# A change to a kernel

A Trainium2 kernel in Tile for eight cores. Each change is traced through the code before it is run; then its result is given, and at the end why.

## The inputs

From the reference program:

~~~python
kernel_name = 'mk_flamingo_gated_d1_seqx_r8_43b7f8'
~~~

The reference program's inputs, by name, type and shape, before any split over the cores:

~~~text
x: bfloat16 [32, 100, 128]
ctx_512: bfloat16 [32, 1444, 64]
g_xattn: bfloat16 [1]
g_ffn: bfloat16 [1]
L0_xattn_Wq: bfloat16 [128, 128]
L0_xattn_Wkv: bfloat16 [256, 64]
L0_xattn_Wo: bfloat16 [128, 128]
L0_ffn_wqkv: bfloat16 [24, 128]
L0_ffn_w1: bfloat16 [8, 704, 128]
L0_ffn_w2: bfloat16 [8, 128, 352]
~~~

## The kernel

This version passes the check below.

~~~python
import contextlib
import concourse.bass as bass
import concourse.tile as tile
from concourse import mybir
from concourse.masks import make_identity
DT = mybir.dt
AF = mybir.ActivationFunctionType
ALU = mybir.AluOpType
AX = mybir.AxisListType
ET = mybir.EngineType
BF, F16, F32, F32R, I32 = DT.bfloat16, DT.float16, DT.float32, DT.float32r, DT.int32
NB, NQ, NK, D, L = 4, 100, 1444, 128, 64
NH, HD = 16, 8
E, F = 8, 352
SHIFT = 8.0
SCALE = HD ** -0.5
CORES = ("core_a", "core_b", "hbm")
KMAP = {}
for _s in range(6):
    for _p in range(2):
        KMAP[2 * _s + _p] = (_s if _p == 0 else 4 + _s) if _s < 4 else (8 + (_s - 4) if _p == 0 else 10 + (_s - 4))
def input_shard_spec():
    return {"x": (CORES, None, None), "ctx_512": (CORES, None, None)}
def kernel(tc, ins, outs):
    nc = tc.nc
    out = outs[0]
    x, ctx = ins["x"], ins["ctx_512"]
    V, G, A, T = nc.vector, nc.gpsimd, nc.scalar, nc.tensor
    with (
        tc.sbuf_pool(name="const", bufs=1) as cp,
        tc.sbuf_pool(name="work", bufs=2) as wp,
        tc.sbuf_pool(name="pbuf", bufs=4) as pb,
        tc.tile_pool(name="dram", bufs=1, space=bass.MemoryType.DRAM) as dp,
        contextlib.ExitStack() as stack,
        tc.manual_schedule(engines={ET.PE, ET.Activation, ET.DVE, ET.Pool, ET.SP}),
    ):
        pools = {}
        turn = [0]
        def ring(dtype=F32):
            turn[0] += 1
            return pools["m"].tile([128, 2, 512 if dtype == F32 else 1024], dtype, name="sc", tag=f"sc{turn[0] % 3}", bufs=1)
        def misc_tile(dtype=F32):
            return pools["m"].tile([128, 512 if dtype == F32 else 1024], dtype, name="misc", tag="misc", bufs=1)
        x_sb = cp.tile([NQ, NB, D], BF, name="x_sb")
        zz = cp.tile([128, NB, 12, L], BF, name="zz")
        wq_sb = cp.tile([128, D], BF, name="wq_sb")
        wk_sb = cp.tile([128, 2, L], BF, name="wk_sb")
        wo_sb = cp.tile([128, D], BF, name="wo_sb")
        wg_sb = cp.tile([24, D], BF, name="wg_sb")
        w1T = cp.tile([128, 2, E * F], BF, name="w1T")
        w2_sb = cp.tile([128, E, F], BF, name="w2_sb")
        g2 = cp.tile([128, 2], BF, name="g2")
        wrm = cp.tile([128, 512], BF, name="wrm")
        V.memset(wrm[:], 0.0)
        G.memset(zz[:, :, 11, :], 0.0)
        nc.sync.dma_start(out=x_sb[:, 0, :], in_=x[0, :, :])
        nc.sync.dma_start(out=zz[:, 0, 0:11, :], in_=ctx[0, 0:1408, :].rearrange("(p c) l -> p c l", p=128))
        nc.sync.dma_start(out=wk_sb[:], in_=ins["L0_xattn_Wkv"][:, :].rearrange("(a p) l -> p a l", a=2))
        nc.sync.dma_start(out=wq_sb[:], in_=ins["L0_xattn_Wq"][:, :])
        for par in range(2):
            nc.sync.dma_start(out=zz[64 * par : 64 * par + 36, par::2, 11, :], in_=ctx[par::2, 1408:1444, :].rearrange("b p l -> p b l"))
        nc.sync.dma_start(out=x_sb[:, 1:4, :], in_=x[1:4, :, :].rearrange("b t d -> t b d"))
        nc.sync.dma_start(out=zz[:, 1:4, 0:11, :], in_=ctx[1:4, 0:1408, :].rearrange("b (p c) l -> p b c l", p=128))
        nc.sync.dma_start(out=wo_sb[:], in_=ins["L0_xattn_Wo"][:, :])
        nc.sync.dma_start(out=wg_sb[:], in_=ins["L0_ffn_wqkv"][:, :])
        nc.sync.dma_start(out=g2[:, 0:1], in_=ins["g_xattn"][:].partition_broadcast(128))
        nc.sync.dma_start(out=g2[:, 1:2], in_=ins["g_ffn"][:].partition_broadcast(128))
        nc.sync.dma_start(out=w2_sb[:], in_=ins["L0_ffn_w2"][:, :, :].rearrange("e h f -> h e f"))
        w1d = dp.tile([2, E * F, D], BF, name="w1d")
        for a in range(2):
            nc.sync.dma_start(out=w1d[a].rearrange("(e f) h -> e f h", e=E), in_=ins["L0_ffn_w1"][:, a * F : (a + 1) * F, :])
        for a in range(2):
            nc.sync.dma_start_transpose(w1T[:, a : a + 1, :], w1d[a])
        idf = cp.tile([128, 128], F32, name="idf")
        idb = cp.tile([128, 128], BF, name="idb")
        hmask = cp.tile([128, 4], F32, name="hmask")
        nshift = cp.tile([128, 1], F32, name="nshift")
        nhalf = cp.tile([128, 4], F32, name="nhalf")
        tri = cp.tile([128, 8, 8], F32, name="tri")
        th = cp.tile([128, 2], F32, name="th")
        V.memset(nshift[:], 1.0)
        A.activation(th[:, 0:1], nshift[:], AF.Sqrt)
        make_identity(nc, idf[:])
        V.tensor_copy(idb[:], idf[:])
        V.tensor_reduce(hmask[:], idf[:].rearrange("p (g j d) -> p j g d", g=4, j=4), axis=AX.XY, op=ALU.add)
        V.memset(nhalf[:], -0.5)
        st = cp.tile([NQ, NB, 6], F32, name="st")
        mv = cp.tile([NQ, NB, 2], F32, name="mv")
        ve = cp.tile([NQ, NB], F32, name="ve")
        rs = cp.tile([NQ, NB], F32, name="rs")
        xn = cp.tile([NQ, NB, D], F32, name="xn")
        def rsqrt(dst, v, var, w):
            G.tensor_scalar(v, var, 1e-5, None, op0=ALU.add)
            G.tensor_tensor(dst, v, nhalf[0:NQ, 0:w], op=ALU.pow)
        def ln1_stats(b0, b1):
            for b in range(b0, b1):
                V.bn_stats(st[:, b, :], x_sb[:, b, :])
            for b in range(b0, b1):
                V.bn_aggr(mv[:, b, :], st[:, b, :])
            if b0 == 0:
                A.activation(ve[:, 0:1], mv[:, 0, 1:2], AF.Sqrt, bias=1e-5)
                A.activation(th[:, 0:1], nshift[:], AF.Exp)
                V.reciprocal(rs[:, 0:1], ve[:, 0:1])
            else:
                rsqrt(rs[:, b0:b1], ve[:, b0:b1], mv[:, b0:b1, 1], b1 - b0)
        def ln1_norm(b0, b1):
            for b in range(b0, b1):
                V.tensor_scalar(xn[:, b, :], x_sb[:, b, :], mv[:, b, 0:1], rs[:, b : b + 1], op0=ALU.subtract, op1=ALU.mult)
        def ln1(b0, b1):
            ln1_stats(b0, b1)
            ln1_norm(b0, b1)
        wqT = cp.tile([128, 128], F32, name="wqT")
        woT = cp.tile([128, 128], F32, name="woT")
        wgT = cp.tile([128, 24], F32, name="wgT")
        wkT = cp.tile([128, 128], BF, name="wkT")
        wvT = cp.tile([128, 128], BF, name="wvT")
        kt = [cp.tile([128, 12, 128], F32R, name=f"kt{b}") for b in range(NB)]
        zt = [cp.tile([128, 6, 128], BF, name=f"zt{b}") for b in range(NB)]
        vp = [cp.tile([128, 2, 6, 4, 40], F16, name=f"vp{b}") for b in range(NB)]
        for b in range(NB):
            G.memset(vp[b][:, :, :, :, 16:24], 1.0)
        xnT = cp.tile([128, NB * NQ], F32, name="xnT")
        qm = cp.tile([128, NB, 4, NQ], F32R, name="qm")
        H = (slice(0, 64), slice(64, 128))
        def zt_mm(b, m, s0=0, s1=6):
            for s in range(s0, s1):
                T.transpose(m[:, s * 128 : (s + 1) * 128], zz[:, b, 2 * s : 2 * s + 2, :].rearrange("p a l -> p (a l)"), idb[:])
        def zt_cp(b, m, E2, s0=0, s1=6):
            E2(zt[b][:, s0:s1, :].rearrange("p s k -> p (s k)"), m[:, s0 * 128 : s1 * 128])
        def k_mm(b, s0, s1, banks, o=0):
            for par in range(2):
                T.matmul(banks[par][:, o : o + 128 * (s1 - s0)], wkT[H[par], :], zt[b][H[par], s0:s1, :], start=True, stop=True)
        def v_mm(b, s0, s1, banks, o=0):
            for s in range(s0, s1):
                for par in range(2):
                    T.matmul(banks[par][:, o + 128 * (s - s0) : o + 128 * (s - s0 + 1)], zt[b][H[par], s, :], wvT[H[par], :], start=True, stop=True)
        def k_cp(b, s0, s1, src, E2, par=None):
            n = s1 - s0
            k0 = 0 if s0 == 0 else 8
            if par is None:
                E2(kt[b][:, k0 : k0 + 2 * n, :].rearrange("p (a c) k -> p a (c k)", a=2), src)
            else:
                E2(kt[b][:, k0 + par * n : k0 + (par + 1) * n, :].rearrange("p c k -> p (c k)"), src)
        def v_cp(b, s0, s1, src, E2):
            for lo, d in ((0, 0), (16, 24)):
                E2(
                    vp[b][:, :, s0:s1, :, d : d + 16].rearrange("p a s g m -> p a (s g) m"),
                    src.rearrange("p a (x m) -> p a x m", m=32)[:, :, :, lo : lo + 16],
                )
        def kv_mm(b, i):
            t = ring()
            bk = (t[:, 0, :], t[:, 1, :])
            if i == 1:
                k_mm(b, 0, 4, bk)
            elif i == 2:
                k_mm(b, 4, 6, bk)
                v_mm(b, 4, 6, bk, 256)
            else:
                v_mm(b, 0, 4, bk)
            return t
        def kv_cp(b, i, t):
            c = V.tensor_copy
            if i == 1:
                k_cp(b, 0, 4, t[:], c)
            elif i == 2:
                k_cp(b, 4, 6, t[:, :, 0:256], c)
                v_cp(b, 4, 6, t[:, :, 256:512], c)
            else:
                v_cp(b, 0, 4, t[:], c)
        def s_mm(b, c, h, ps=None):
            ps = ring() if ps is None else ps
            for gg in range(2):
                g = 2 * h + gg
                r = slice(32 * g, 32 * g + 32)
                if c < 11:
                    T.matmul(ps[:, gg, 0:400], kt[b][r, KMAP[c], :], qm[r, b, :, :].rearrange("p j q -> p (j q)"), start=True, stop=True)
                else:
                    for par in range(2):
                        T.matmul(ps[H[par], gg, 0:400], kt[b + par][r, KMAP[11], H[par]], qm[r, b + par, :, :].rearrange("p j q -> p (j q)"), start=True, stop=True)
            return ps
        def s_act(p, h, ps):
            A.activation(p[:, 2 * h : 2 * h + 2, :], ps[:, :, 0:400], AF.Exp, bias=-SHIFT, scale=SCALE)
        def av(os, b, c, p, first, last):
            r0, r1 = (0, 128) if c < 11 else (64 * (b % 2), 64 * (b % 2) + 36)
            for w, (lo, hi, c0) in enumerate(((300, 400, 8), (0, 300, 0))):
                for g in range(4):
                    T.matmul(os[32 * g : 32 * g + 32, lo:hi], vp[b][r0:r1, c % 2, c // 2, g, c0 : c0 + 32], p[r0:r1, g, lo:hi], start=first and w == 0, stop=last, skip_group_check=True)
        w2T = cp.tile([128, 22, 128], BF, name="w2T")
        def small_weights():
            A.activation(th[:], g2[:], AF.Tanh)
            mt = misc_tile(BF)
            T.transpose(mt[:, 0:128], wo_sb[:], idb[:])
            T.transpose(mt[:, 128:152], wg_sb[:], idb[0:24, 0:24])
            V.tensor_scalar(woT[:], mt[:, 0:128], th[:, 0:1], None, op0=ALU.mult)
            V.tensor_copy(wgT[:], mt[:, 128:152])
            G.memset(tri[:], 1.0)
            G.affine_select(out=tri[:], in_=tri[:], pattern=[[1, 8], [-1, 8]], compare_op=ALU.is_gt, fill=0.0, base=0, channel_multiplier=0)
            yield
        def w2_steps():
            for n0 in range(0, 22, 5):
                n1 = min(n0 + 5, 22)
                mt = misc_tile(BF)
                for c in range(n0, n1):
                    T.transpose(mt[:, 128 * (c - n0) : 128 * (c - n0) + 128], w2_sb[:].rearrange("p e f -> p (e f)")[:, c::22], idb[:])
                V.tensor_copy(w2T[:, n0:n1, :].rearrange("p c h -> p (c h)"), mt[:, 0 : (n1 - n0) * 128])
                yield
        x1s = cp.tile([NQ, NB, D], F32, name="x1s")
        xn2b = cp.tile([128, NB, NQ], BF, name="xn2b")
        gateB = cp.tile([128, NB, NQ], BF, name="gateB")
        gsc = cp.tile([NQ, NB], F32, name="gsc")
        res = [cp.tile([128, 2 if i == 0 else 1, D], BF, name=f"res{i}") for i in range(3)]
        for r in res:
            G.memset(r[96:128, :, :], 0.0)
        every = [cp.tile([128, 8, 2 if i == 0 else 1, D], BF, name=f"every{i}") for i in range(3)]
        RES = {0: (0, 0), 1: (0, 1), 2: (1, 0), 3: (2, 0)}
        late_act, now_act, ready3 = [], [], []
        def exp_tanh(dst, src, shape, name):
            t = wp.tile(shape, F32, name=name + "t")
            d = wp.tile(shape, F32, name=name + "d")
            A.activation(t[:], src, AF.Tanh, scale=0.5)
            V.tensor_scalar(d[:], t[:], -1.0, 1.0, op0=ALU.mult, op1=ALU.add)
            V.reciprocal(d[:], d[:])
            V.scalar_tensor_tensor(dst, t[:], 1.0, d[:], op0=ALU.add, op1=ALU.mult)
        late_act, now_act, ready3 = [], [], []
        def post(os, b, tail):
            ps = misc_tile
            osb = wp.tile([128, 400], F32, name="osb")
            V.tensor_copy(osb[:], os[:, 0:400])
            yield
            ot = ps()
            for j in range(4):
                T.transpose(ot[0:NQ, 128 * j : 128 * j + 128], osb[:, NQ * j : NQ * j + NQ], idf[:])
            otv = ot[0:NQ, :].rearrange("p (j g r) -> p j g r", j=4, g=4)
            r = wp.tile([NQ, 4, 4], F32, name="rcp")
            V.reciprocal(r[:, 0:3, :], otv[:, 0:3, :, 16])
            V.reciprocal(r[:, 3, :], otv[:, 3, :, 8])
            on = wp.tile([NQ, 4, 4, 8], F32, name="on")
            for j in range(4):
                o0 = (0, 8, 24, 24)[j]
                V.tensor_tensor(on[:, :, j, :], otv[:, j, :, o0 : o0 + 8], r[:, j, :].unsqueeze(2).to_broadcast([NQ, 4, 8]), op=ALU.mult)
            yield
            mt = ps()
            T.transpose(mt[:, 0:NQ], on[:].rearrange("p g j d -> p (g j d)"), idf[0:NQ, 0:NQ])
            onT = wp.tile([128, NQ], F32, name="onT")
            V.tensor_copy(onT[:], mt[:, 0:NQ])
            yield
            ma = ps()
            T.matmul(ma[0:NQ, 0:128], onT[:], woT[:], start=True, stop=True)
            x1 = x1s[:, b, :]
            V.tensor_tensor(x1, ma[0:NQ, 0:128], x_sb[:, b, :], op=ALU.add)
            st2 = wp.tile([NQ, 6], F32, name="st2")
            mv2 = wp.tile([NQ, 2], F32, name="mv2")
            rs2 = wp.tile([NQ, 1], F32, name="rs2")
            ve2 = wp.tile([NQ, 1], F32, name="ve2")
            V.bn_stats(st2[:], x1)
            V.bn_aggr(mv2[:], st2[:])
            rsqrt(rs2[:], ve2[:], mv2[:, 1:2], 1)
            yield
            xn2 = wp.tile([NQ, D], F32, name="xn2")
            V.tensor_scalar(xn2[:], x1, mv2[:, 0:1], rs2[:], op0=ALU.subtract, op1=ALU.mult)
            yield
            mx = ps()
            T.transpose(mx[:, 0:NQ], xn2[:], idf[0:NQ, 0:NQ])
            xn2T = wp.tile([128, NQ], F32, name="xn2T")
            V.tensor_copy(xn2T[:], mx[:, 0:NQ])
            if tail:
                V.tensor_copy(xn2b[:, b, :], mx[:, 0:NQ])
            else:
                G.tensor_copy(xn2b[:, b, :], xn2T[:])
            if tail:
                ready3.append(1)
            yield
            if not tail:
                yield
            mg = ps()
            T.matmul(mg[0:NQ, 0:24], xn2T[:], wgT[:], start=True, stop=True)
            qkv = wp.tile([NQ, 24], F32, name="qkv")
            V.tensor_copy(qkv[:], mg[0:NQ, 0:24])
            S3 = [NQ, 8, 8]
            pr = wp.tile(S3, F32, name="g_pr")
            mx8 = wp.tile([NQ, 8], F32, name="g_mx")
            V.tensor_tensor(pr[:], qkv[:, 0:8].unsqueeze(2).to_broadcast(S3), qkv[:, 8:16].unsqueeze(1).to_broadcast(S3), op=ALU.mult)
            V.tensor_reduce(mx8[:], pr[:], axis=AX.X, op=ALU.max)
            V.tensor_tensor(pr[:], pr[:], mx8[:].unsqueeze(2).to_broadcast(S3), op=ALU.subtract)
            ex = wp.tile([NQ, 2, 8, 8], F32, name="g_ex")
            if tail:
                yield
                exp_tanh(ex[:, 0, :, :], pr[:], S3, "g_ex")
                yield
            else:
                late_act.append(lambda: A.activation(ex[:, 0, :, :], pr[:], AF.Exp))
                yield
                yield
            nd = wp.tile([NQ, 2, 8], F32, name="g_nd")
            rd = wp.tile([NQ, 8], F32, name="g_rd")
            lg = wp.tile([NQ, 8], F32, name="g_lg")
            V.tensor_tensor(ex[:, 1, :, :], ex[:, 0, :, :], qkv[:, 16:24].unsqueeze(1).to_broadcast(S3), op=ALU.mult)
            V.tensor_reduce(nd[:], ex[:], axis=AX.X, op=ALU.add)
            V.reciprocal(rd[:], nd[:, 0, :])
            if tail:
                yield
            V.tensor_tensor(lg[:], nd[:, 1, :], rd[:], op=ALU.mult)
            m1 = wp.tile([NQ, 1], F32, name="g_m1")
            V.tensor_reduce(m1[:], lg[:], axis=AX.X, op=ALU.max, negate=True)
            el = wp.tile([NQ, 8], F32, name="g_el")
            if tail:
                lm = wp.tile([NQ, 8], F32, name="g_lm")
                V.tensor_scalar(lm[:], lg[:], m1[:], None, op0=ALU.add)
                yield
            else:
                late_act.append(lambda: A.activation(el[:], lg[:], AF.Exp, bias=m1[:]))
                yield
            gab = wp.tile([NQ, 8, 2, 8], F32, name="g_ab")
            num = wp.tile([NQ, 8], F32, name="g_num")
            other = lg[:].unsqueeze(1).to_broadcast(S3)
            own = lg[:].unsqueeze(2).to_broadcast(S3)
            V.tensor_tensor(gab[:, :, 1, :], other, own, op=ALU.is_equal)
            V.tensor_tensor(gab[:, :, 0, :], other, own, op=ALU.is_gt)
            V.tensor_tensor(gab[:, :, 1, :], gab[:, :, 1, :], tri[0:NQ], op=ALU.mult)
            V.tensor_reduce(num[:], gab[:], axis=AX.XY, op=ALU.add)
            if tail:
                yield
                exp_tanh(el[:], lm[:], [NQ, 8], "g_el")
            yield
            gr = wp.tile([NQ, 8, 16], F32, name="g_r")
            S16 = [NQ, 8, 16]
            V.scalar_tensor_tensor(gr[:], num[:].unsqueeze(2).to_broadcast(S16), 2.0, el[:].unsqueeze(2).to_broadcast(S16), op0=ALU.is_lt, op1=ALU.mult)
            yield
            mr = ps()
            T.transpose(mr[:, 0:NQ], gr[:].rearrange("p e i -> p (e i)"), idf[0:NQ, 0:NQ])
            V.tensor_copy(gateB[:, b, :], mr[:, 0:NQ])
            gs = wp.tile([NQ, 1], F32, name="g_s")
            V.tensor_reduce(gs[:], gr[:, :, 0], axis=AX.X, op=ALU.add)
            V.reciprocal(gs[:], gs[:])
            V.tensor_tensor(gsc[:, b : b + 1], gs[:], th[0:NQ, 1:2], op=ALU.mult)
            gated.add(b)
            todo, late[:] = late[:], []
            for a in todo:
                f_gate(*a)
            yield
        FC = [(0, 5), (5, 10), (10, 14), (14, 18), (18, 22)]
        hgs = {}
        def f_mm(b, k, warm=0):
            c0, c1 = FC[k]
            pf = ring()
            if warm:
                T.matmul(pf[:, 0, 0:warm], wrm[:, 0:128], wrm[:, 0:warm], start=True, stop=True)
            for a in range(2):
                for c in range(c0, c1):
                    T.matmul(pf[:, a, (c - c0) * NQ : (c - c0 + 1) * NQ], w1T[:, a, c::22], xn2b[:, b, :], start=True, stop=True)
            return pf
        def f_tanh(b, k, pf):
            n = (FC[k][1] - FC[k][0]) * NQ
            t = wp.tile([128, 5 * NQ], BF, name="f_t")
            A.activation(t[:, 0:n], pf[:, 0, 0:n], AF.Tanh, scale=0.5)
            return t
        def f_act(b, k, pf, t, tail=False):
            c0, c1 = FC[k]
            n = (c1 - c0) * NQ
            if k == 0:
                hgs[b] = wp.tile([128, 22, NQ], BF, name="hg", bufs=4)
            u = wp.tile([128, 5 * NQ], BF, name="f_u")
            h = hgs[b][:, c0:c1, :]
            if tail:
                gsb = wp.tile([128, 5 * NQ], BF, name="f_g")
                A.copy(gsb[:, 0:n], pf[:, 1, 0:n])
                gin = gsb[:, 0:n]
            else:
                gin = pf[:, 1, 0:n]
            V.scalar_tensor_tensor(u[:, 0:n], t[:, 0:n], 1.0, pf[:, 0, 0:n], op0=ALU.add, op1=ALU.mult)
            V.tensor_tensor(h.rearrange("p a q -> p (a q)"), u[:, 0:n], gin, op=ALU.mult)
        gated, late = set(), []
        def f_gate(b, k, E2):
            if b not in gated:
                late.append((b, k, E2))
                return
            c0, c1 = FC[k]
            E2.tensor_tensor(hgs[b][:, c0:c1, :], hgs[b][:, c0:c1, :], gateB[:, b, :].unsqueeze(1).to_broadcast([128, c1 - c0, NQ]), op=ALU.mult)
        def w2_mm(b, py, c0, c1):
            for c in range(c0, c1):
                T.matmul(py[0:NQ, 0:128], hgs[b][:, c, :], w2T[:, c, :], start=c == 0, stop=c == 21)
        def f_out(b, py):
            i, s = RES[b]
            V.scalar_tensor_tensor(res[i][0:NQ, s, :], py[0:NQ, 0:128], gsc[:, b : b + 1], x1s[:, b, :], op0=ALU.mult, op1=ALU.add)
        def f_second(b):
            py = misc_tile()
            w2_mm(b, py, 0, 22)
            f_out(b, py)
            yield
        def send(i):
            n = every[i].shape[2] * D
            ev = every[i][:].rearrange("p r b d -> p r (b d)")
            with tc.collective(replica_groups=[list(range(8))], shared_outs=[ev], sems=1) as cc:
                (recv,) = cc.sems
                inc = cc.remote_dma_broadcast_einops(ev, res[i][:].rearrange("p b d -> p (b d)"), remote_sem=recv, repeat="R p f -> S p R f")
                cc.wait_inc(recv, inc, acquire=[ev])
            b0, b1 = ((0, 2), (2, 3), (3, 4))[i]
            for b in range(b0, b1):
                o = out[:, :, :].rearrange("(r b) t d -> b t r d", b=NB)[b]
                for hf in range(2):
                    (nc.sync if hf else (A if i == 2 else nc.sync)).dma_start(out=o[:, 4 * hf : 4 * hf + 4, :], in_=every[i][0:NQ, 4 * hf : 4 * hf + 4, b - b0, :])
        pools["m"] = stack.enter_context(tc.psum_pool(name="ps", bufs=1))
        def spin(t, *ws):
            for w in ws:
                T.matmul(t[:, 0:w], wrm[:, 0:128], wrm[:, 0:w], start=False, stop=False, skip_group_check=True)
        turn[0] = 1
        s0 = ring()
        V.memset(s0[:, 0, :], 0.0)
        turn[0] = 0
        spin(s0[:, 0, :], *[512] * 6)
        tz = ring(BF)[:, 0, :]
        tw = pools["m"].tile([128, 1024], BF, name="os", bufs=1)
        ln1(0, 1)
        zt_mm(0, tz)
        zt_cp(0, tz, V.tensor_copy)
        for i in range(2):
            for par in range(2):
                T.transpose(tw[H[par], 128 * i : 128 * i + 128], wk_sb[:, i, :], idb[:])
        T.transpose(tw[:, 256:384], wq_sb[:], idb[:])
        spin(s0[:, 0, :], 256)
        tx = misc_tile()
        T.transpose(tx[:, 0:NQ], xn[:, 0, :], idf[0:NQ, 0:NQ])
        V.tensor_copy(wkT[:], tw[:, 0:128])
        A.copy(wqT[:], tw[:, 256:384])
        V.tensor_copy(xnT[:, 0:NQ], tx[:, 0:NQ])
        turn[0] = 2
        tk = ring()
        k_mm(0, 0, 4, (tk[:, 0, :], tk[:, 1, :]))
        tp = misc_tile()
        T.matmul(tp[:, 0:NQ], wqT[:], xnT[:, 0:NQ], start=True, stop=True)
        k_cp(0, 0, 4, tk[:, 0, :], A.copy, 0)
        V.tensor_tensor(qm[:, 0, :, :], tp[:, 0:NQ].unsqueeze(1).to_broadcast([128, 4, NQ]), hmask[:].unsqueeze(2).to_broadcast([128, 4, NQ]), op=ALU.mult)
        A.copy(wvT[:], tw[:, 128:256])
        k_cp(0, 0, 4, tk[:, 1, :], V.tensor_copy, 1)
        spin(s0[:, 0, :], 512, 512, 256)
        left = {}
        oss = {}
        def seq(*gens):
            for g in gens:
                yield from g
        def rest_q():
            ln1_stats(1, 4)
            yield
            yield from z_step(1)
            ln1_norm(1, 4)
            yield
            yield from z_step(2)
            mx = misc_tile()
            for b in range(1, NB):
                T.transpose(mx[:, (b - 1) * NQ : b * NQ], xn[:, b, :], idf[0:NQ, 0:NQ])
            V.tensor_copy(xnT[:, NQ : NB * NQ], mx[:, 0 : 3 * NQ])
            yield
            for b in range(1, NB):
                mq = misc_tile()
                T.matmul(mq[:, 0:NQ], wqT[:], xnT[:, b * NQ : (b + 1) * NQ], start=True, stop=True)
                V.tensor_tensor(qm[:, b, :, :], mq[:, 0:NQ].unsqueeze(1).to_broadcast([128, 4, NQ]), hmask[:].unsqueeze(2).to_broadcast([128, 4, NQ]), op=ALU.mult)
                yield
        def z_step(b):
            m = misc_tile(BF)
            zt_mm(b, m)
            zt_cp(b, m, V.tensor_copy)
            yield
        SS = [(b, c) for b in range(NB) for c in range(12 if b % 2 == 0 else 11)]
        XX = {0: ("K", 0, 3)}
        for n, u in zip([3, 5, 7, 9, 11, 13, 15, 17, 18, 20], [("K", 0, 2)] + [("K", b, i) for b, i in ((1, 1), (1, 3), (1, 2), (2, 1), (3, 1), (3, 2), (3, 3), (2, 3), (2, 2))]):
            XX[n] = u
        FN = []
        for n, u in zip(FN, [("F", b, i) for b in (0, 1, 2) for i in range(5)]):
            XX[n] = u
        N = len(SS)
        state = {}
        gens = [seq(rest_q(), small_weights(), z_step(3), w2_steps())]
        posts, fsec = [], []
        def pop(gens):
            while gens:
                try:
                    next(gens[0])
                    return True
                except StopIteration:
                    gens.pop(0)
            return False
        def pop_posts():
            live = False
            for g in list(posts):
                try:
                    next(g)
                    live = True
                except StopIteration:
                    posts.remove(g)
            return live
        def mm(n, h):
            if n < N:
                state[n, h] = s_mm(*SS[n], h)
        turn[0] = 2
        state[0, 0] = s_mm(*SS[0], 0, s0)
        mm(0, 1)
        pend = []
        oss[0] = pools["m"].tile([128, 512], F32, name="os", bufs=1)
        def finish(last=False):
            while pend:
                if pend[0][1] == 0 and pend[0][0] > 0 and len(pend) == 1 and not last:
                    break
                finish1(*pend.pop(0))
        def finish1(b, c, p):
            if c == 0 and b > 0:
                oss[b] = pools["m"].tile([128, 512], F32, name="os", bufs=1)
            if c < 11:
                av(oss[b], b, c, p, c == 0, False)
            else:
                left[b] = left[b + 1] = p
            if c == (11 if b % 2 == 0 else 10):
                av(oss[b], b, 11, left[b], False, True)
                if b < NB - 1:
                    gp = post(oss[b], b, False)
                    next(gp)
                    posts.append(gp)
        for n in range(N):
            b, c = SS[n]
            X = XX.get(n)
            p = cp.tile([128, 4, 4 * NQ], F16, name=f"pl{b}") if c == 11 else pb.tile([128, 4, 4 * NQ], F16, name="p")
            if X is not None:
                xt = kv_mm(X[1], X[2])
            if pend:
                finish()
            sp = oss[SS[n - 1][0]][:] if n and 0 < SS[n - 1][1] < 10 else None
            mm(n + 1, 0)
            mm(n + 1, 1)
            if n == 0:
                spin(oss[0][:], 400, 400, 400)
            elif X is None and sp is not None:
                spin(sp, 512)
            elif sp is not None:
                spin(sp, 200)
            if X is not None:
                kv_cp(X[1], X[2], xt)
            pop_posts() or pop(gens)
            if n % 12 in (5, 7, 8, 10) and posts:
                pop(gens)
            s_act(p, 0, state.pop((n, 0)))
            s_act(p, 1, state.pop((n, 1)))
            while now_act:
                now_act.pop(0)()
            now_act[:], late_act[:] = late_act[:], []
            pend.append((b, c, p))
        finish(True)
        units = [(b, k) for b in range(NB) for k in range(5)]
        tiles, lag = [], []
        nu = [0]
        def f_ahead(most=3):
            while len(tiles) < most and nu[0] + len(tiles) < len(units):
                b, k = units[nu[0] + len(tiles)]
                if b == 3 and not ready3:
                    return
                tiles.append(f_mm(b, k))
        def f_next():
            if not tiles:
                return False
            b, k = units[nu[0]]
            pf = tiles.pop(0)
            c0, c1 = FC[k]
            n = (c1 - c0) * NQ
            if k == 0:
                hgs[b] = wp.tile([128, 22, NQ], BF, name="hg", bufs=4)
            s = wp.tile([128, 5 * NQ], BF, name="f_t", bufs=4)
            A.activation(s[:, 0:n], pf[:, 0, 0:n], AF.Silu)
            gin = pf[:, 1, 0:n]
            if nu[0] % 4:
                gsb = wp.tile([128, 5 * NQ], BF, name="f_g", bufs=4)
                A.copy(gsb[:, 0:n], gin)
                gin = gsb[:, 0:n]
            E2 = G if nu[0] in (0, 1, 2, 5, 6, 8, 9, 11, 12, 14, 18, 19) else V
            def elementwise():
                V.tensor_tensor(hgs[b][:, c0:c1, :].rearrange("p a q -> p (a q)"), s[:, 0:n], gin, op=ALU.mult)
                f_gate(b, k, E2)
            lag.append(elementwise)
            if len(lag) > 1 or nu[0] == len(units) - 1:
                lag.pop(0)()
            if nu[0] == len(units) - 1:
                lag.pop(0)()
            nu[0] += 1
            return True
        pys = {}
        def second_mm(b):
            pys[b] = misc_tile() if b == 3 else pools["m"].tile([128, 512], F32, name="os", bufs=1)
            w2_mm(b, pys[b], 0, 22)
        todo2 = []
        def later(i):
            while todo2 and todo2[0][0] <= i:
                todo2.pop(0)[1]()
        def out2(b):
            f_out(b, pys.pop(b))
            if b == 1:
                send(0)
            elif b == 2:
                send(1)
        def burn(k):
            t = misc_tile()
            for _ in range(k):
                T.matmul(t[:], wrm[:, 0:128], wrm[:], start=True, stop=True)
        gp = post(oss[3], 3, True)
        next(gp)
        pop_posts()
        f_ahead(1)
        alive, it = True, 0
        while alive or tiles or nu[0] < len(units):
            for rep_ in range(2 if it > 5 else 1):
                u = nu[0]
                if f_next() and u % 5 == 4 and u < 15:
                    todo2.append((it + (3 if it < 6 else 2), lambda b=u // 5: second_mm(b)))
                    todo2.append((it + (4 if it < 6 else 3), lambda b=u // 5: out2(b)))
                if rep_ == 0 and it > 5:
                    f_ahead(2)
            if alive:
                alive = next(gp, "end") != "end"
            later(it)
            f_ahead()
            if nu[0] > 13 and alive:
                burn(3)
            it += 1
        later(999)
        second_mm(3)
        f_out(3, pys.pop(3))
        send(2)
~~~

## The check

Each version is built for the chip and then run in the instruction-level simulator with its race detector on. The run must end, and the outputs must be finite and agree with the reference within bounds. A version can fail by a data race, a semaphore race, a deadlock, NaN or inf, wrong values, a read of memory that it has not written, or a refusal by the build. The simulator fills memory that was never written with NaN and refuses most reads of bytes that still belong to an earlier tile. Tile gives a tile its slot at its first write; tiles of one tag take their slots in the order in which the code first writes them, while other ready work may be reordered; a deadlock over slots is found when the kernel is built.

## Change 1, to the kernel above

~~~diff
--- before.py
+++ after.py
@@ -12,7 +12,8 @@
 NB, NQ, NK, D, L = 4, 100, 1444, 128, 64
 NH, HD = 16, 8
 E, F = 8, 352
-SHIFT = 8.0
+SHIFT = 9.0
+SUM_MIN, SUM_MAX = 0.004, 1e9
 SCALE = HD ** -0.5
 CORES = ("core_a", "core_b", "hbm")
 KMAP = {}
@@ -115,6 +116,8 @@
         wkT = cp.tile([128, 128], BF, name="wkT")
         wvT = cp.tile([128, 128], BF, name="wvT")
         kt = [cp.tile([128, 12, 128], F32R, name=f"kt{b}") for b in range(NB)]
+        ones = cp.tile([128, 2], BF, name="ones")
+        V.memset(ones[:], 1.0)
         zt = [cp.tile([128, 6, 128], BF, name=f"zt{b}") for b in range(NB)]
         vp = [cp.tile([128, 2, 6, 4, 40], F16, name=f"vp{b}") for b in range(NB)]
         for b in range(NB):
@@ -208,10 +211,13 @@
         xn2b = cp.tile([128, NB, NQ], BF, name="xn2b")
         gateB = cp.tile([128, NB, NQ], BF, name="gateB")
         gsc = cp.tile([NQ, NB], F32, name="gsc")
-        res = [cp.tile([128, 2 if i == 0 else 1, D], BF, name=f"res{i}") for i in range(3)]
+        okay = cp.tile([NQ, NB, 16], F32, name="okay")
+        WID = (2 * D + 2, D, D)
+        res = [cp.tile([128, WID[i]], BF, name=f"res{i}") for i in range(3)]
         for r in res:
-            G.memset(r[96:128, :, :], 0.0)
-        every = [cp.tile([128, 8, 2 if i == 0 else 1, D], BF, name=f"every{i}") for i in range(3)]
+            G.memset(r[96:128, :], 0.0)
+        G.memset(res[0][:, 2 * D : 2 * D + 2], 1.0)
+        every = [cp.tile([128, 8, WID[i]], BF, name=f"every{i}") for i in range(3)]
         RES = {0: (0, 0), 1: (0, 1), 2: (1, 0), 3: (2, 0)}
         late_act, now_act, ready3 = [], [], []
         def exp_tanh(dst, src, shape, name):
@@ -222,7 +228,7 @@
             V.reciprocal(d[:], d[:])
             V.scalar_tensor_tensor(dst, t[:], 1.0, d[:], op0=ALU.add, op1=ALU.mult)
         late_act, now_act, ready3 = [], [], []
-        def post(os, b, tail):
+        def post(os, b, tail, redo=False):
             ps = misc_tile
             osb = wp.tile([128, 400], F32, name="osb")
             V.tensor_copy(osb[:], os[:, 0:400])
@@ -234,6 +240,11 @@
             r = wp.tile([NQ, 4, 4], F32, name="rcp")
             V.reciprocal(r[:, 0:3, :], otv[:, 0:3, :, 16])
             V.reciprocal(r[:, 3, :], otv[:, 3, :, 8])
+            if not redo:
+                V.tensor_scalar(okay[:, b, :], r[:].rearrange("p a g -> p (a g)"), 1.0 / SUM_MIN, None, op0=ALU.is_lt)
+                V.scalar_tensor_tensor(okay[:, b, :], r[:].rearrange("p a g -> p (a g)"), 1.0 / SUM_MAX, okay[:, b, :], op0=ALU.is_gt, op1=ALU.mult)
+                if b == 3:
+                    V.tensor_reduce(res[0][0:NQ, 2 * D : 2 * D + 1], okay[:], axis=AX.XY, op=ALU.min)
             on = wp.tile([NQ, 4, 4, 8], F32, name="on")
             for j in range(4):
                 o0 = (0, 8, 24, 24)[j]
@@ -381,24 +392,23 @@
                 T.matmul(py[0:NQ, 0:128], hgs[b][:, c, :], w2T[:, c, :], start=c == 0, stop=c == 21)
         def f_out(b, py):
             i, s = RES[b]
-            V.scalar_tensor_tensor(res[i][0:NQ, s, :], py[0:NQ, 0:128], gsc[:, b : b + 1], x1s[:, b, :], op0=ALU.mult, op1=ALU.add)
+            V.scalar_tensor_tensor(res[i][0:NQ, D * s : D * s + D], py[0:NQ, 0:128], gsc[:, b : b + 1], x1s[:, b, :], op0=ALU.mult, op1=ALU.add)
         def f_second(b):
             py = misc_tile()
             w2_mm(b, py, 0, 22)
             f_out(b, py)
             yield
         def send(i):
-            n = every[i].shape[2] * D
-            ev = every[i][:].rearrange("p r b d -> p r (b d)")
+            ev = every[i][:]
             with tc.collective(replica_groups=[list(range(8))], shared_outs=[ev], sems=1) as cc:
                 (recv,) = cc.sems
-                inc = cc.remote_dma_broadcast_einops(ev, res[i][:].rearrange("p b d -> p (b d)"), remote_sem=recv, repeat="R p f -> S p R f")
+                inc = cc.remote_dma_broadcast_einops(ev, res[i][:], remote_sem=recv, repeat="R p f -> S p R f")
                 cc.wait_inc(recv, inc, acquire=[ev])
             b0, b1 = ((0, 2), (2, 3), (3, 4))[i]
             for b in range(b0, b1):
                 o = out[:, :, :].rearrange("(r b) t d -> b t r d", b=NB)[b]
                 for hf in range(2):
-                    (nc.sync if hf else (A if i == 2 else nc.sync)).dma_start(out=o[:, 4 * hf : 4 * hf + 4, :], in_=every[i][0:NQ, 4 * hf : 4 * hf + 4, b - b0, :])
+                    (nc.sync if hf else (A if i == 2 else nc.sync)).dma_start(out=o[:, 4 * hf : 4 * hf + 4, :], in_=every[i][0:NQ, 4 * hf : 4 * hf + 4, D * (b - b0) : D * (b - b0) + D])
         pools["m"] = stack.enter_context(tc.psum_pool(name="ps", bufs=1))
         def spin(t, *ws):
             for w in ws:
@@ -614,10 +624,83 @@
                 alive = next(gp, "end") != "end"
             later(it)
             f_ahead()
-            if nu[0] > 13 and alive:
+            if nu[0] > 13 and 3 not in gated:
                 burn(3)
             it += 1
         later(999)
         second_mm(3)
+        flg = cp.tile([128, 1], BF, name="flg")
+        cnt = cp.tile([1, 1], I32, name="cnt")
+        V.tensor_reduce(flg[:], every[0][:, :, 2 * D], axis=AX.X, op=ALU.min)
+        pc = pools["m"].tile([128, 512], F32, name="os", bufs=1)
+        T.matmul(pc[0:1, 0:1], flg[:], ones[:, 0:1], start=True, stop=True)
         f_out(3, pys.pop(3))
         send(2)
+        V.tensor_copy(cnt[:], pc[0:1, 0:1])
+        def exact():
+            onef = cp.tile([128, 128], F32, name="onef")
+            V.memset(onef[:], 1.0)
+            mxs = cp.tile([NQ, NB, 16], F32, name="mxs")
+            mp = cp.tile([NQ, 2], F32, name="mp")
+            shift = [cp.tile([128, 16, NQ], F32, name=f"shift{b}") for b in range(NB)]
+            for b in range(NB):
+                G.memset(shift[b][:], 0.0)
+            for b in range(NB):
+                par = b % 2
+                for h in range(16):
+                    r = slice(32 * (h // 4), 32 * (h // 4) + 32)
+                    q = qm[r, b, h % 4, :]
+                    t, u = ring(), misc_tile()
+                    for lo in (0, 1):
+                        T.matmul(t[0:NQ, lo, :], q, kt[b][r, 4 * lo : 4 * lo + 4, :].rearrange("p c k -> p (c k)"), start=True, stop=True)
+                    T.matmul(u[0:NQ, 0:384], q, kt[b][r, 8:11, :].rearrange("p c k -> p (c k)"), start=True, stop=True)
+                    T.matmul(u[0:NQ, 384:420], q, kt[b][r, 11, 64 * par : 64 * par + 36], start=True, stop=True)
+                    V.tensor_reduce(mp[:, 0:1], t[0:NQ, :, :], axis=AX.XY, op=ALU.max)
+                    V.tensor_reduce(mp[:, 1:2], u[0:NQ, 0:420], axis=AX.X, op=ALU.max)
+                    V.tensor_tensor(mxs[:, b, h : h + 1], mp[:, 0:1], mp[:, 1:2], op=ALU.max)
+                u = misc_tile()
+                T.transpose(u[0:16, 0:NQ], mxs[:, b, :], idf[0:NQ, 0:NQ])
+                mt = wp.tile([16, NQ], F32, name="mt")
+                V.tensor_scalar(mt[:], u[0:16, 0:NQ], -1.0, None, op0=ALU.mult)
+                V.tensor_tensor(shift[b][0:16, :, :], mt[:].unsqueeze(1).to_broadcast([16, 16, NQ]), idf[0:16, 0:16].unsqueeze(2).to_broadcast([16, 16, NQ]), op=ALU.mult)
+            left, units = {}, []
+            for b, c in SS:
+                if c == 0:
+                    os = pools["m"].tile([128, 512], F32, name="os", bufs=1)
+                p = left.setdefault((b, "p"), cp.tile([128, 4, 4 * NQ], F16, name=f"pl{b}x")) if c == 11 else pb.tile([128, 4, 4 * NQ], F16, name="p")
+                for h in range(2):
+                    t = ring()
+                    for gg in range(2):
+                        g = 2 * h + gg
+                        r = slice(32 * g, 32 * g + 32)
+                        for par in range(1 if c < 11 else 2):
+                            hp = slice(0, 128) if c < 11 else H[par]
+                            kk = kt[b + par][r, KMAP[c], :] if c < 11 else kt[b + par][r, KMAP[11], H[par]]
+                            T.matmul(t[hp, gg, 0:400], kk, qm[r, b + par, :, :].rearrange("p j q -> p (j q)"), start=True, stop=False, skip_group_check=True)
+                            T.matmul(t[hp, gg, 0:400], onef[:, hp], shift[b + par][:, 4 * g : 4 * g + 4, :].rearrange("p j q -> p (j q)"), start=False, stop=True, skip_group_check=True)
+                    for r in [(0, 128)] if c < 11 else [(0, 36), (64, 100)]:
+                        A.activation(p[r[0] : r[1], 2 * h : 2 * h + 2, :], t[r[0] : r[1], :, 0:400], AF.Exp, scale=SCALE)
+                if c < 11:
+                    av(os, b, c, p, c == 0, False)
+                if c == (11 if b % 2 == 0 else 10):
+                    av(os, b, 11, left[b - b % 2, "p"], False, True)
+                    gated.discard(b)
+                    for _ in post(os, b, False, True):
+                        while late_act:
+                            late_act.pop(0)()
+            for b in range(NB):
+                for k in range(5):
+                    c0, c1 = FC[k]
+                    n = (c1 - c0) * NQ
+                    pf = f_mm(b, k)
+                    sl = wp.tile([128, 5 * NQ], BF, name="f_t", bufs=4)
+                    A.activation(sl[:, 0:n], pf[:, 0, 0:n], AF.Silu)
+                    V.tensor_tensor(hgs[b][:, c0:c1, :].rearrange("p a q -> p (a q)"), sl[:, 0:n], pf[:, 1, 0:n], op=ALU.mult)
+                    f_gate(b, k, V)
+                second_mm(b)
+                f_out(b, pys.pop(b))
+            for i in range(3):
+                send(i)
+        good = nc.values_load(cnt[:], min_val=0, max_val=128)
+        with tc.If(good < 128, preferred_fallthrough_block=False):
+            exact()
~~~

### Trace

1. The diff, hunk by hunk.
 - `SHIFT` goes from 8.0 to 9.0; `SUM_MIN, SUM_MAX` are added.
 - `ones` [128, 2] BF is set by `V.memset`.
 - `okay` [NQ, 4, 16] F32 is added. `res` becomes flat with widths 258, 128, 128; `every` becomes [128, 8, width]; columns 256:258 of `res[0]` are set to 1.0.
 - `post` gains `redo`, writes `okay`, and for b = 3 writes column 256 of `res[0]`.
 - `f_out` and `send` use flat indices.
 - `burn` is conditioned on `3 not in gated`.
 - The tail adds `flg`, `cnt`, a PSUM tile `pc` under tag `os`, and `exact()` under `tc.If(good < 128 ...)`, which includes three more collectives.

2. Does SHIFT 9 break the exponentials? With 1444 keys and near-zero scores the sum is about 1444 × 1.23e-4 = 0.18, and its reciprocal of about 5.6 lies below 1/0.004 = 250 and above 1e-9. A typical p of 1.2e-4 is a normal fp16, and the shift cancels in the quotient. `bias=-SHIFT` is a float of the same kind as before. Values hold for ordinary scores; larger or smaller sums trip the flag.

3. Is `okay` complete before the reduction? The second step of each `post` writes `okay[:, b, :]` from `r`, whose four rows are filled by the two reciprocals just above. Generators for b = 0, 1, 2 enter `posts` in the main loop. The last, for b = 2, starts near n = 35, and the remaining iterations pop it past its second step. For b = 3, `next(gp)` runs the first step before the loop and trip it = 0 runs the second. All 64 entries per row exist when `V.tensor_reduce(res[0][0:NQ, 256:257], ...)` reads them.

4. Is the flag in `res[0]` before `send(0)`? Unit u = 9 comes at about it = 6 to 8 and `out2(1)` comes trips later; the flag is traced at it = 0. Rows 100 to 127 keep 1.0, because `G.memset(res[0][:, 256:258], 1.0)` follows the memset of rows 96:128. The Pool writes and the later Vector write share bytes of one tile, so Tile orders them. Column 257 is written on all rows too. Nothing unwritten is sent: rows 0:100 of columns 0:256 come from `f_out(0)` and `f_out(1)`, the flag on rows 0:100 of column 256 from `V.tensor_reduce`, the rest from the memsets.

5. Flat indexing: `D * s : D * s + D` with RES gives 0:128, 128:256 for `res[0]` and 0:128 for the others. Output reads use `D * (b - b0)`, giving 0 and 128. Row r of `every[0]` starts at 516·r bytes, a multiple of 2. Shapes of `ev` [128, 8, 258] and `res` [128, 258] match "R p f -> S p R f".

6. The `burn` condition: `gated.add(3)` happens before the generator's last yield, so burns only stop earlier. Each burn tile under `misc` is written at once and is not held.

7. The count: `flg` takes the min of eight 0/1 values per partition, and the matmul with `ones` has K = 128, M = 1, N = 1, so `pc[0:1, 0:1]` is at most 128, exact in fp32. The `os` slot was last used by `pys[2]`, read by `f_out(2)` in `later(999)` at the latest; `second_mm(3)` uses `misc`. `V.tensor_copy(cnt, pc)` releases it. The read of `every[0]` follows `acquire=[ev]`. A min into bf16 loses nothing; the reduction is not an accumulation by add.

8. Can cores disagree on the branch and strand a collective? Each core reads the same eight rows of `every[0]`, so `cnt` is equal on all, and all skip or all enter.

9. PSUM and tags in `exact`: `sc0..2` take 2 banks each, `misc` and `os` one each, 8 in total, unchanged. `t` uses two whole banks, `u` 420 of 512 columns. Each `os` is written at c = 0 after the previous `post` copied it. Slots come in code order, with no tile held across a later request for its tag.

10. Does the added shift matmul land properly? `start=True` from the 32-row matmul clears its bank and quadrants; the `onef` matmul with `start=False` then adds. In c = 11 the two `par` outputs lie on partitions 0:64 and 64:128, different quadrants, so one clear does not harm the other; the Trainium skill's PSUM page says the zero region is per bank and quadrant. A 32-row tile and a full 128-row matmul in one bank are a question: the page warns of two row tiles of one tiling mode. Here the second uses all rows, the first's included, and matmuls start and complete in program order, as the TensorE page states. No fault follows.

11. Head mapping: h = 4g + j, `r` begins at 32·(h // 4), `qm` index h % 4; `shift[b][h, h', q]` is nonzero only on h = h', so `onef` sums to −max for h', and slice 4g:4g+4 matches "p j q". Leftover keys sit at kt[11] columns 64·par to +36, matching `zz`. Rows 36:64 of `pl{b}x` stay unwritten, but `av` reads only r0 to r0 + 36.

12. Late actions: the loop over `post(os, b, False, True)` pops `late_act` after every yield, before the next step reads `ex` or `el`. `gated.discard(b)` is undone before `f_gate`, and `hgs[b]` still owns its slot of four.

13. Space: `exact` adds four shifts of 6400 B, two `pl` tiles of 3200 B and under 2 KiB of small tiles, about 33 KiB. The earlier pools come to roughly 160 KiB, so about 193 KiB against 208; not near the 5 KiB margin.

14. Remote overwrite of `every[0]` in the second `send(0)`: it goes through the same `tc.collective` with `shared_outs`, whose peers wait for ready signals. `res` rewriting in `f_out` is ordered by Tile against the earlier send.

15. Weighing: no certain fault was found. The riskiest new accesses are the flag column sent with `res[0]`, closed by the it = 0 write preceding `send(0)`, and the conditional collectives, closed by all cores computing the same `cnt`. What remains is builder behaviour for `values_load` and a collective under `tc.If`, which the printed lines do not show to fail. The forecast is a pass.

Verdict before the run: it passes the check (chance of passing: 71 in 100).

### Result

The version passed the check.

## Why change 1 passed

A near version read memory that it had not written, or went out of bounds:

~~~text
concourse.bass_interp.WorkerFailure: Worker process crashed during simulation: 1 (exit code 1), 2 (exit code 1), 3 (exit code 1), 5 (exit code 1), 6 (exit code 1), 7 (exit code 1), 8 (exit code 1)
Worker 1 raised RuntimeError: Attempt to read data for sbuf tensor res0_189 (id: 54) accessed memory that's partially uninitialized
(The other workers' errors are in this exception's `raised`, and on stderr.)
~~~

From that version to this one:

~~~diff
--- before.py
+++ after.py
@@ -217,5 +217,5 @@
         for r in res:
             G.memset(r[96:128, :], 0.0)
-        G.memset(res[0][96:128, 2 * D : 2 * D + 2], 1.0)
+        G.memset(res[0][:, 2 * D : 2 * D + 2], 1.0)
         every = [cp.tile([128, 8, WID[i]], BF, name=f"every{i}") for i in range(3)]
         RES = {0: (0, 0), 1: (0, 1), 2: (1, 0), 3: (2, 0)}
@@ -639,9 +639,11 @@
         V.tensor_copy(cnt[:], pc[0:1, 0:1])
         def exact():
-            onef = cp.tile([16, 128], F32, name="onef")
+            onef = cp.tile([128, 128], F32, name="onef")
             V.memset(onef[:], 1.0)
             mxs = cp.tile([NQ, NB, 16], F32, name="mxs")
             mp = cp.tile([NQ, 2], F32, name="mp")
-            shift = [cp.tile([16, 16, NQ], F32, name=f"shift{b}") for b in range(NB)]
+            shift = [cp.tile([128, 16, NQ], F32, name=f"shift{b}") for b in range(NB)]
+            for b in range(NB):
+                G.memset(shift[b][:], 0.0)
             for b in range(NB):
                 par = b % 2
@@ -661,5 +663,5 @@
                 mt = wp.tile([16, NQ], F32, name="mt")
                 V.tensor_scalar(mt[:], u[0:16, 0:NQ], -1.0, None, op0=ALU.mult)
-                V.tensor_tensor(shift[b][:], mt[:].unsqueeze(1).to_broadcast([16, 16, NQ]), idf[0:16, 0:16].unsqueeze(2).to_broadcast([16, 16, NQ]), op=ALU.mult)
+                V.tensor_tensor(shift[b][0:16, :, :], mt[:].unsqueeze(1).to_broadcast([16, 16, NQ]), idf[0:16, 0:16].unsqueeze(2).to_broadcast([16, 16, NQ]), op=ALU.mult)
             left, units = {}, []
             for b, c in SS:
~~~

The easiest place to break is the widened send. `res[0]` now has 258 columns, and `remote_dma_broadcast_einops(ev, res[i][:], ...)` reads all of them on 128 rows. Column 256 receives the flag on rows 0:100 from the `V.tensor_reduce` into `2 * D : 2 * D + 1`. Column 257 is padding: no later line writes it. `G.memset(res[0][:, 2 * D : 2 * D + 2], 1.0)` alone gives it a value on every row, and gives rows 100:128 of the flag column the neutral 1.0.

In the near version that memset covered only `[96:128, ...]`, so column 257 on rows 0:96 was never written. Its message, "sbuf tensor res0_189 ... partially uninitialized", names the same tile; it does not name the instruction, but the broadcast in `send` is the only line of the code that reads `res[0]`. The deciding rule is the check's: a `repeat=` broadcast that reads memory not yet written fails, even if nobody uses the value.

The other risks close in the code. The reduction for b = 3 is traced at it = 0, before `send(0)`. `flg` reads `every[0]`, which is in `acquire=[ev]`, so it waits for the count although `cc.wait_inc` itself holds no engine. All cores read the same gathered flags, so their branches agree. Whether the fallback arm ran is not shown.

On a chip. No chip run of this version is shown, and a pass in the simulator leaves that open.

The trace in hindsight. The forecast was right. Step 4 decided it: "Column 257 is written on all rows too", with columns 0:256 from `f_out`, the flag from `V.tensor_reduce` and the remainder from memsets. The near version's message confirms that this coverage is necessary. The pass settles that the build accepts `values_load` and a collective under `tc.If`, the doubt left in step 15. It does not settle the numerical claims of steps 10 and 11 about `exact`: execution of that arm is not shown. Step 13 relied on a rough total and step 14 on collective behaviour beyond the printed lines.

To carry over. When a sent tile is widened for a flag, check that every row of every added column, padding included, is written before the whole-tile send.
